# A change to a kernel

A Trainium2 kernel in raw Bass. Each change is traced through the code before it is run; then its result is given, and at the end why.

## The inputs

From the reference program:

~~~python
kernel_name = 'mk_flamingo_gated_d4_seqx_r8_20a6da'
~~~

The reference program's inputs, by name, type and shape:

~~~text
x: float32 [4, 256, 256]
ctx_1024: float32 [4, 256, 128]
fside_BxS2xS2_0: float32 [4, 256, 256]
g_xattn: float32 [4]
g_ffn: float32 [4]
L0_xattn_Wq: float32 [128, 128]
L0_xattn_bq: float32 [128]
L0_xattn_Wk: float32 [128, 128]
L0_xattn_bk: float32 [128]
L0_ffn_gate_W_packed: int32 [2048, 128]
L0_ffn_gate_scales: float32 [2048, 8]
L0_ffn_up_W_packed: int32 [2048, 128]
L0_ffn_up_scales: float32 [2048, 8]
L0_ffn_down_W_packed: int32 [256, 1024]
L0_ffn_down_scales: float32 [256, 64]
L1_ffn_Wr: float32 [16, 256]
L1_ffn_bias: float32 [16]
L1_ffn_Wg: float32 [16, 256, 128]
L1_ffn_Wu: float32 [16, 256, 128]
L1_ffn_Wd: float32 [16, 128, 256]
L1_ffn_sWg: float32 [256, 128]
L1_ffn_sWu: float32 [256, 128]
L1_ffn_sWd: float32 [128, 256]
L2_xattn_Wq: float32 [256, 256]
L2_xattn_bq: float32 [256]
L2_xattn_Wk: float32 [128, 256]
L2_xattn_bk: float32 [256]
L2_xattn_Wv: float32 [128, 256]
L2_xattn_bv: float32 [256]
L2_xattn_Wkv_dca: float32 [128, 512]
L2_xattn_bkv_dca: float32 [512]
L2_xattn_qn_w: float32 [16]
L2_xattn_qn_b: float32 [16]
L2_xattn_kn_w: float32 [16]
L2_xattn_kn_b: float32 [16]
L2_xattn_kn_dca_w: float32 [16]
L2_xattn_kn_dca_b: float32 [16]
L2_xattn_Wo: float32 [256, 256]
L2_xattn_bo: float32 [256]
L2_ffn_ln_w: float32 [256]
L2_ffn_ln_b: float32 [256]
L2_ffn_W1: float32 [1024, 256]
L2_ffn_b1: float32 [1024]
L2_ffn_W2: float32 [256, 1024]
L2_ffn_b2: float32 [256]
L3_xattn_in_proj_w: float32 [256, 128]
L3_xattn_conv_w: float32 [256, 1, 4]
L3_xattn_conv_b: float32 [256]
L3_xattn_x_proj_w: float32 [40, 256]
L3_xattn_dt_proj_w: float32 [256, 8]
L3_xattn_dt_proj_b: float32 [256]
L3_xattn_A_log: float32 [256, 16]
L3_xattn_D: float32 [256]
L3_ffn_gate_w: float32 [8, 256]
L3_ffn_gate_proj: float32 [8, 176, 256]
L3_ffn_up_proj: float32 [8, 176, 256]
L3_ffn_down_proj: float32 [8, 256, 176]
~~~

## The kernel

This version passes the check below. Parts that the changes do not touch are left out, as marked.

~~~python
from contextlib import ExitStack
import concourse.bass as bass
from concourse import mybir
P = 128
B, S, D, C = 4, 256, 256, 128
T = B * S
NT = T // P
KD = D // P
HALF = T // 2
TPH = HALF // P
LN_EPS = 1e-5
ROUND = 12582912.0
# ... lines 13 to 23 left out
class Steps:
    def __init__(self, eng, sem):
        self.eng, self.sem, self.n = eng, sem, 0
    def mark(self, ins):
        ins.then_inc(self.sem, 1)
        self.n += 1
    def settle(self):
        self.eng.wait_ge(self.sem, self.n)
# ... lines 32 to 34 left out
def build(nc, a, out):
    with ExitStack() as ctx:
        def sb(name, shape, dt=F32):
            return ctx.enter_context(nc.sbuf_tensor(name, shape, dt))
        s_out = ctx.enter_context(nc.semaphore("out_stored"))
        held = []
        def sem(name):
            held.append(nc.alloc_semaphore(name=name))
            return held[-1]
# ... lines 44 to 49 left out
        ps = ctx.enter_context(nc.psum_tensor("ps", [P, 8, 512], F32))
        psb = ps[:, :, :].rearrange("p b n -> p (b n)").bitcast(BF16).rearrange("p (b n) -> p b n", b=8)
        x = sb("x", [P, NT, D])
        h = sb("h", [P, NT, D])
        hT = sb("hT", [P, KD, T])
        ctxT = sb("ctxT", [P, T])
        yssm = sb("yssm", [P, KD, T])
        ident = sb("ident", [P, P])
        identb = sb("identb", [P, P], BF16)
        iota = sb("iota", [P, P])
        pcol = sb("pcol", [P, 1])
        cnt1 = sb("cnt1", [P, P])
        tri, ones = sb("tri", [P, P], BF16), sb("ones", [P, P], BF16)
        tg = sb("tg", [P, 8])
        lnst = sb("lnst", [P, NT, 6])
        lnmv = sb("lnmv", [P, NT, 2])
        lnsd = sb("lnsd", [P, 2, NT])
        dt_late, du_late = sb("dt_late", [P, KD, HALF]), sb("du_late", [P, KD, HALF])
        alog_late = sb("alog_late", [P, KD, 16])
        W1q = sb("W1q", [P, KD, 4 * D], BF16)
        W2q = sb("W2q", [P, 4 * D // P, D], BF16)
        regA = sb("regA", [P, 12288])
        g8 = sb("g8", [P, 8])
        rt3, rt7 = sb("rt3", [P, KD, 16]), sb("rt7", [P, KD, 8])
# ... lines 74 to 79 stand in the diff
        high = ExitStack()
        regC = high.enter_context(nc.sbuf_tensor("regC", [P, WORDS_C], F32, side="right"))
        class Arena:
            def __init__(self, *regs):
                self.regs = [[r, 0, r.shape[1]] for r in regs]
            def take(self, shape, dt=F32):
                n = 1
                for s in shape:
                    n *= s
                words = n if dt in (F32, I32, U32) else (n + 1) // 2
                words = (words + 7) // 8 * 8
                for r in self.regs:
                    if r[1] + words <= r[2]:
                        v = r[0][:, r[1]:r[1] + (n if dt in (F32, I32, U32) else n // 2)]
                        r[1] += words
                        break
                else:
                    raise ValueError(f"arena full for {shape}: {[(q[1], q[2]) for q in self.regs]}")
                if dt != F32:
                    v = v.bitcast(dt)
                if len(shape) > 1:
                    names = "abcde"[:len(shape)]
                    v = v.rearrange(f"p ({' '.join(names)}) -> p {' '.join(names)}",
                                    **{k: s for k, s in zip(names[1:], shape[1:])})
                return v
# ... lines 105 to 109 left out
        def norm_on_vector(dve, v, s_var, s_sd, s_h, interleave=False, src=x, dst=h):
# ... lines 111 to 116 left out
            nc.vector.tensor_scalar(lnsd[:, 0, :], lnmv[:, :, 1], LN_EPS, None, ALU.add).then_inc(s_var, 1)
            dve.wait_ge(s_sd, 1)
            v.link(nc.vector.reciprocal(lnsd[:, 0, :], lnsd[:, 1, :]))
            for t in range(NT):
# ... lines 121 to 124 left out
                nc.vector.tensor_scalar(o, i, lnmv[:, t, 0:1], lnsd[:, 0, t:t + 1],
                                        ALU.subtract, ALU.mult).then_inc(s_h, 1)
        def norm_on_scalar(act, s_var, s_sd):
            act.wait_ge(s_var, 1)
            nc.scalar.activation(lnsd[:, 1, :], lnsd[:, 0, :], ACT.Sqrt).then_inc(s_sd, 1)
        def turn_on_tensor(pe, src, bank0, s_src, src_at, s_turned, dst_psum=None, idn=None, after=None):
            pt = ps if dst_psum is None else dst_psum
# ... lines 132 to 141 left out
        def turned(bank, pt=None):
# ... lines 143 to 148 left out
        def load_packed(sp, s_pk):
            for i, nm in enumerate(("gate", "up", "down")):
                sp.dma_start(raw[i], a[f"L0_{nm}_pk"]).then_inc(s_pk[i], 16)
                for g in range(8):
                    sp.dma_start(scl[i][16 * g:16 * g + 16, :],
                                 a[f"L0_{nm}_sc"][g, :].partition_broadcast(16)).then_inc(s_pk[i], 16)
# ... lines 155 to 173 left out
        def stage0():
# ... lines 175 to 181 left out
            s_c, s_x, s_in = sem("s0_context"), sem("s0_x"), sem("s0_constants")
            s_var, s_sd, s_h = sem("s0_var"), sem("s0_sd"), sem("s0_h")
            s_proj, s_qk, s_en, s_mx = sem("s0_proj"), sem("s0_qk"), sem("s0_en"), sem("s0_mx")
            s_exp, s_att, s_hTp, s_hT = sem("s0_exp"), sem("s0_att"), sem("s0_hTp"), sem("s0_hT")
            s_pk = [sem(f"s0_pk{i}") for i in range(3)]
            s_aTp, s_aT, s_mix, s_v = sem("s0_aTp"), sem("s0_aT"), sem("s0_mix"), sem("s0_v")
            s_tg = sem("s0_gates")
            with nc.Block("stage0") as block:
                @block.sync
                def _(sp):
# ... lines 192 to 194 left out
                    sp.dma_start(ctxT[:, :], a["ctxT"]).then_inc(s_c, 16)
                    sp.dma_start(ident[:, :], a["ident"]).then_inc(s_in, 16)
                    sp.dma_start(g8[:, 0:4], a["g_xattn"].partition_broadcast(P)).then_inc(s_in, 16)
                    sp.dma_start(g8[:, 4:8], a["g_ffn"].partition_broadcast(P)).then_inc(s_in, 16)
                    load_packed(sp, s_pk)
                @block.scalar
                def _(act):
# ... lines 202 to 205 left out
                    for i, dst in enumerate((qT, kT)):
                        for hf in range(2):
                            act.wait_ge(s_proj, 2 * i + hf + 1)
                            nc.scalar.activation(dst[:, hf * HALF:(hf + 1) * HALF], ps[:, 2 * i + hf, :],
                                                 ACT.Identity, bias=bqk[:, i:i + 1]).then_inc(s_qk, 1)
                    for t in range(NT):
                        act.wait_ge(s_mx, t // 2 + 1)
                        nc.scalar.activation(att[:, t, :], ps[:, 4 + t // 2, (t % 2) * S:(t % 2 + 1) * S], ACT.Exp,
                                             bias=nmx[:, t:t + 1], accum_out=den[:, t:t + 1]).then_inc(s_exp, 1)
                    for i in range(NT // 2):
                        act.wait_ge(s_hTp, i + 1)
                        nc.scalar.copy(hT[:, :, i * 2 * P:(i + 1) * 2 * P], turned(i)).then_inc(s_hT, 1)
                @block.tensor
                def _(pe):
# ... lines 220 to 235 left out
                    pe.wait_ge(s_hT, NT // 2)
# ... lines 237 to 288 left out
        def stage1():
# ... lines 290 to 310 left out
            s_bc32, s_bcd, s_late, s_softp = sem("s1_bc32"), sem("s1_bc_stored"), sem("s1_late"), sem("s1_softplus")
            s_var, s_sd, s_h, s_hTp, s_hT = (sem("s1_" + n) for n in ("var", "sd", "h", "hTp", "hT"))
            s_gu, s_gel, s_itm, s_down, s_add, s_v = (sem("s1_" + n) for n in ("gu", "gel", "itm", "down", "add", "v"))
            s_b, s_c, s_bu, s_dA, s_ready, s_scan, s_hc, s_y = (
                sem("s1_" + n) for n in ("brow", "crow", "bu", "dA", "ready", "scan", "hc", "y"))
            s_w, s_xi, s_xc, s_u, s_z, s_xp, s_bcs, s_pre, s_e, s_dt, s_max, s_A, s_skip = (
                sem("m_" + n) for n in "w xi xc u z xp bcs pre e dt max A skip".split())
# ... lines 318 to 328 left out
            with nc.Block("stage1") as block:
                @block.sync
                def _(sp):
                    for dst, nm in ((in_w, "m_in"), (cw, "m_cw"), (alog, "m_alog"), (xp_w, "m_xp"),
                                    (dt_w[3 * NBC:3 * NBC + DTR, :], "m_dtw"), (self_[0:3 * NBC, :], "m_sel")):
                        sp.dma_start(dst, a[nm]).then_inc(s_w, 16)
# ... lines 335 to 338 left out
                def _(act):
                    def decays(g):
# ... lines 341 to 345 left out
                        for k in range(KD):
                            src = half(dt, k, hf).rearrange("p (b l) -> p b l", b=HB)[:, :, 1:S]
                            nc.scalar.activation(dA[:, g % RD, k, :, 1:S], src, ACT.Exp,
                                                 scale=alog[:, k, n:n + 1]).then_inc(s_dA, 1)
# ... lines 350 to 391 left out
                def _(pe):
                    def row(g, j):
                        hf, n = divmod(g, NST)
                        if g == 0:
                            pe.wait_ge(s_max, KD)
                        else:
                            pe.wait_ge((s_bu, s_hc)[j], g)
                        r = j * NST + n
                        nc.tensor.matmul(ps[:, 6 + j, :], selb[0:3 * NBC, r:r + 1].broadcast_to([3 * NBC, P]),
                                         bcs[0:3 * NBC, hf * HALF:(hf + 1) * HALF],
                                         start=True, stop=True).then_inc((s_b, s_c)[j], 1)
# ... lines 403 to 595 left out
        def stage2():
# ... lines 597 to 625 left out
            with nc.Block("stage2") as block:
# ... lines 627 to 631 left out
                def _(act):
# ... lines 633 to 638 left out
                    def scale_rows(r, src, tk, q):
                        act.wait_ge(s_rec, r + 1)
                        for t in range(NT // 2, NT):
                            nc.scalar.activation(q[:, t, :], src[:, t, :], ACT.Copy,
                                                 scale=tk[:, 2, t:t + 1]).then_inc(s_sc, 1)
# ... lines 644 to 665 left out
                def _(pe):
# ... lines 667 to 677 left out
                    for j in range(2):
                        pe.wait_ge(s_q, j + 1)
# ... lines 680 to 724 left out
                def _(dve):
# ... lines 726 to 751 left out
                    dve.wait_ge(s_hT, 4)
# ... lines 753 to 782 left out
                    nc.vector.tensor_tensor(tiles(wd2, S), tiles(ctxT[:, :], S),
                                            am2[:, 2, :].unsqueeze(2).broadcast_to([P, B, S]), ALU.mult).then_inc(s_as, 1)
# ... lines 785 to 801 left out
        def stage6():
            ar = Arena(regC)
            sil, gated = ar.take([NT, D]), ar.take([NT, D])
            s_var, s_sd, s_h, s_sil, s_gt, s_gP, s_v = (sem("s6_" + n) for n in ("var sd h sil gt gP v").split())
            with nc.Block("stage6") as block:
                @block.scalar
                def _(act):
                    norm_on_scalar(act, s_var, s_sd)
                    for t in range(NT):
                        act.wait_ge(s_h, t + 1)
# ... lines 812 to 836 left out
        s_w3, s_w7 = (ctx.enter_context(nc.semaphore(n)) for n in ("w3_loaded", "w7_loaded"))
        NE3, NE7, F7 = 16, 8, 176
        KD_SLOTS = 2 * T
        NC3, NC7 = NE3 + 1, NE7 * F7 // P
        UW = 6 * P
        UW3, NB3 = 4 * P + D, (KD_SLOTS + NE3 * (P - 1)) // P
        W3 = regB[:, 0:NC3 * UW3]
# ... lines 844 to 846 left out
        def load_w3(sp):
            src, rec = a["L1_w"], W3.rearrange("p (c n) -> p c n", n=UW3)
            for j in range(2):
                for k in range(KD):
                    sp.dma_start(rec[:, :, (2 * k + j) * P:(2 * k + j + 1) * P],
                                 src[:, :, (2 * j + k) * P:(2 * j + k + 1) * P]).then_inc(s_w3, 16)
            sp.dma_start(rec[:, :, 4 * P:], src[:, :, 4 * P:]).then_inc(s_w3, 16)
            sp.dma_start(rt3[:, :, :], a["L1_router"]).then_inc(s_w3, 16)
            sp.dma_start(bias3[:, :], a["L1_bias"].partition_broadcast(P)).then_inc(s_w3, 16)
# ... lines 856 to 872 left out
        def mx_limit(dst, tmp, am, s_done):
            nc.vector.tensor_tensor(dst, tmp, mx_wide(am, 2, tmp.shape[1]), ALU.min).then_inc(s_done, 1)
# ... lines 875 to 879 left out
        s_w5 = ctx.enter_context(nc.semaphore("w5_loaded"))
# ... lines 881 to 897 left out
        def turn_w5(pe, wq5, s_wq, s_wqT):
# ... lines 899 to 904 left out
            for k in range(FF // P):
                for o in range(KD):
                    c0 = (k % 4) * D + o * P
# ... lines 908 to 910 left out
        def keep_w5(act, s_wqT):
# ... lines 912 to 914 left out
            nc.scalar.copy(W2q[:, :, :].rearrange("p (b k) n -> p b (k n)", b=2), psb[:, 4:6, 0:FF])
        def moe_stage(tag, E, NC, W, router, gate_col, s_weights, loads, ar, parts, sel_name,
                      shared=False, bias=None, with_w5=False, store=False):
# ... lines 918 to 922 left out
            top, idx, idf, wk = ar.take([NT, 8]), ar.take([NT, 8], U32), ar.take([NT, 2]), ar.take([NT, 2])
# ... lines 924 to 926 left out
            if with_w5:
                raw5, wq5, tmp5, am5 = ar.take([2, KD * FF]), ar.take([2, KD * FF], BF16), ar.take([QW]), ar.take([3, QW // BLK])
                s_wq, s_wqT = sem(f"{tag}_wq"), sem(f"{tag}_wqT")
            (s_var, s_sd, s_h, s_hTp, s_hT, s_v, s_lg, s_ein, s_exp, s_comb, s_cTp, s_cT, s_gu, s_gel, s_itm, s_down,
             s_add, s_tw, s_hL, s_wH, s_wL, s_sl, s_sel, s_zero) = (sem(f"{tag}_" + n) for n in (
                 "var sd h hTp hT v lg ein exp comb cTp cT gu gel itm down add tw hL wH wL sl sel zero").split())
# ... lines 933 to 935 left out
            routed = lambda u: not (shared and u % NC == NC - 1)
            over = lambda v: v.unsqueeze(2).broadcast_to([P, NT, E])
            with nc.Block(tag) as block:
                @block.sync
                def _(sp):
# ... lines 941 to 946 stand in the diff
                            sp.dma_start(out.rearrange("b (h p) d -> p (b h) d", p=P)[:, hf * TPH:(hf + 1) * TPH, :],
                                         x[:, hf * TPH:(hf + 1) * TPH, :]).then_inc(s_out, 16)
                        sp.wait_ge(s_out, 32)
                @block.scalar
                def _(act):
                    def high_part(u):
# ... lines 953 to 956 left out
                        nc.scalar.copy(wP[HI][:, u % RING, :], W[:, u % NC, :]).then_inc(s_wH, 1)
                    for u in range(RING):
                        high_part(u)
                    norm_on_scalar(act, s_var, s_sd)
                    for i in range(NT // 2):
                        act.wait_ge(s_hTp, i + 1)
                        nc.scalar.copy(hT[:, :, i * 2 * P:(i + 1) * 2 * P], turned(2 + i)).then_inc(s_hT, 1)
                    act.wait_ge(s_ein, 1)
                    if shared:
# ... lines 966 to 976 left out
                    nc.scalar.copy(cS[0:KC, :], ps[0:KC, 6:8, :].rearrange("p b n -> p (b n)")).then_inc(s_cT, 1)
# ... lines 978 to 993 left out
                def _(pe):
                    turn_on_tensor(pe, h, 2, s_h, lambda t: t + 1, s_hTp)
                    pe.wait_ge(s_hT, NT // 2)
# ... lines 997 to 1002 left out
                    def products(u):
# ... lines 1004 to 1009 left out
                        for j in range(2):
                            for k in range(KD):
                                for n, (pw, ph) in enumerate(PRODUCTS):
                                    c0 = (2 * j + k) * P
# ... lines 1014 to 1054 left out
                def _(dve):
# ... lines 1056 to 1058 left out
                    for i in range(NT // 2):
                        dve.wait_ge(s_hT, i + 1)
# ... lines 1061 to 1113 left out
                    for u in range(NU):
# ... lines 1115 to 1124 left out
                                                ALU.subtract).then_inc(s_itm, 1)
                        if u == NC:
                            add_half(0)
# ... lines 1128 to 1133 stand in the diff
            fsize = [min(P, F - i * P) for i in range(FT)]
            GU = 2 * F
            DOWN = KD * GU
# ... lines 1137 to 1139 left out
            top, idx, idf, wk = ar.take([NT, 8]), ar.take([NT, 8], U32), ar.take([NT, 2]), ar.take([NT, 2])
# ... lines 1141 to 1163 left out
            if with_w5:
                raw5, wq5, tmp5, am5 = ar.take([2, KD * FF]), ar.take([2, KD * FF], BF16), ar.take([QW]), ar.take([3, QW // BLK])
                s_wq, s_wqT = sem(f"{tag}_wq"), sem(f"{tag}_wqT")
            NS = NT if shared else 0
            (s_var, s_sd, s_h, s_hTp, s_hT, s_v, s_lg, s_ein, s_exp, s_hrow, s_unit, s_both, s_rank, s_tokr, s_ohr, s_inv, s_eb, s_rid,
             s_xTp, s_xT, s_gu, s_sil, s_itm, s_iTp, s_iT, s_y, s_yo, s_x) = (sem(f"{tag}_" + n) for n in (
                 "var sd h hTp hT v lg ein exp hrow unit both rank tokr ohr inv eb rid "
                 "xTp xT gu sil itm iTp iT y yo x").split())
            s_got = [sem(f"{tag}_got{i}") for i in range(NG)]
            s_st = [sem(f"{tag}_stored{i}") for i in range(NY)]
            s_yk = [sem(f"{tag}_yk{i}") for i in range(NT)]
            over = lambda v: v.unsqueeze(2).broadcast_to([P, NT, E])
            xrows = out.rearrange("b (h p) d -> p (b h) d", p=P)
            with nc.Block(tag) as block:
                @block.sync
                def _(sp):
                    if with_w5:
                        load_w5(sp, raw5)
                    for i in range(2):
                        sp.wait_ge(s_h, NT // 2 * (i + 1))
                        sp.dma_start(h_rows.rearrange("(t p) d -> p t d", p=P)[:, i * NT // 2:(i + 1) * NT // 2, :],
                                     h[:, i * NT // 2:(i + 1) * NT // 2, :]).then_inc(s_hrow, 16)
                    for b in range(NB):
                        sp.wait_ge(s_yo, b + 1)
# ... lines 1188 to 1213 left out
                def _(act):
                    norm_on_scalar(act, s_var, s_sd)
                    for i in range(NT // 2):
                        act.wait_ge(s_hTp, i + 1)
                        nc.scalar.copy(hT[:, :, i * 2 * P:(i + 1) * 2 * P], turned(2 + i)).then_inc(s_hT, 1)
# ... lines 1219 to 1244 left out
                def _(pe):
                    turn_on_tensor(pe, h, 2, s_h, lambda t: t + 1, s_hTp)
                    pe.wait_ge(s_hT, NT // 2)
# ... lines 1248 to 1324 left out
                def _(dve):
# ... lines 1326 to 1440 left out
                    for t in range(NT):
                        dve.wait_ge(s_yk[t], 32)
                        if shared:
                            dve.wait_ge(s_x, t + 1)
                        v.link(nc.vector.scalar_tensor_tensor(x[:, t, :], yk[:, 0, t, :], wk[:, t, 0:1], x[:, t, :],
                                                              ALU.mult, ALU.add))
# ... lines 1447 to 1483 stand in the diff
            pvT = ar.take([2, 2 * S])
# ... lines 1485 to 1524 stand in the diff
                            sp.wait_ge(s_lhc, g - 1)
                        for j in range(2):
                            sp.dma_start(rows_l[:, g % 2, j, :], bc_rows[j * NST + n, HALF:T].partition_broadcast(P)
                                         ).then_inc(s_lrow[g % 2], 16)
                @block.gpsimd
                def _(pool):
                    c = ctxT[:, :].rearrange("p (b two n) -> p b two n", two=2, n=P)[:, :, 1, :]
                    nc.gpsimd.tensor_copy(ctxm[:, :, 0:NMAIN - P], c[:, :, 0:NMAIN - P]).then_inc(s_ctx, 1)
# ... lines 1533 to 1575 stand in the diff
                        pool.wait_ge(s_lhc, g + 1)
                        if g >= 1:
                            pool.wait_ge(s_ly, 16 * g)
                        nc.gpsimd.dma_start(yssm[:, :, HALF:T], hcl[:, g % 2], accum_op=ALU.add).then_inc(s_ly, 16)
                    pool.wait_ge(s_ly, 16 * NLATE)
                @block.scalar
                def _(act):
# ... lines 1583 to 1589 stand in the diff
                    def squares(b):
                        act.wait_ge(s_sqi, 2 * b + 2)
                        for i, src in enumerate((kview, groups(q))):
                            nc.scalar.activation(sq[:, i, :].rearrange("p (g d) -> p g d", d=HD),
                                                 src[:, NG * b:NG * (b + 1), :], ACT.Square).then_inc(s_sq, 1)
                    def roots(b):
                        act.wait_ge(s_qv, b + 1)
                        nc.scalar.activation(dev[:, b], st[:, 0], ACT.Sqrt).then_inc(s_qs, 1)
                    keep_kv(0)
                    keep_kv(1)
                    for i in range(NT // 2):
                        act.wait_ge(s_hTp, i + 1)
                        nc.scalar.copy(hT[:, :, i * 2 * P:(i + 1) * 2 * P], turned(4 + i)).then_inc(s_hT, 1)
# ... lines 1603 to 1611 left out
                    def evacuate(b, i, hf):
                        act.wait_ge(s_T, 3 * b + i + 1)
                        if i == 0 and b >= 2:
                            act.wait_ge(s_pv, NH // 2 * (b - 1))
                        dst = (k4T, q4T, q4T)[i]
                        blks = slice(hf * NBLK // 2, (hf + 1) * NBLK // 2)
                        nc.scalar.copy(flat(dst[:, b % 2, blks]), flat(ps[:, 2 * hf:2 * hf + 2, :])).then_inc(s_Te, 1)
                    def exponent(n):
# ... lines 1620 to 1622 left out
                        nc.scalar.activation(prob[:, n % 4, :], ps[:, 4 + n % 2, :], ACT.Exp, scale=SCALE4).then_inc(s_p, 1)
                    def evacuate_values(j):
                        act.wait_ge(s_pv, j + 1)
                        if j >= 2:
                            act.wait_ge(s_pt, j - 1)
                        nc.scalar.copy(pvT[0:VW, j % 2, :], ps[0:VW, 6 + j % 2, :]).then_inc(s_pe, 1)
                    def late_decays(g):
# ... lines 1630 to 1636 stand in the diff
                            src = dt_late[:, k, :].rearrange("p (b l) -> p b l", b=2)[:, :, 1:S]
                            nc.scalar.activation(dAl[:, g % 2, k, :, 1:S], src, ACT.Exp,
                                                 scale=alog_late[:, k, n:n + 1]).then_inc(s_ldA, 1)
                    decays_at = {at[0]: g for g, at in enumerate(LATE)}
                    for b in range(-1, B):
                        for slot in range(NH):
                            n = b * NH + slot + 1
                            if 0 <= n < NHB and b >= 0:
                                exponent(n)
                            if b >= 0 and b * NH + slot in decays_at:
                                late_decays(decays_at[b * NH + slot])
# ... lines 1648 to 1657 left out
                    for i in range(4):
                        act.wait_ge(s_oP, i + 1)
                        nc.scalar.copy(hT[:, :, i * 2 * P:(i + 1) * 2 * P], turned(i)).then_inc(s_oT, 1)
                @block.tensor
                def _(pe):
                    def project_kv(t):
# ... lines 1664 to 1687 stand in the diff
                        project_kv(2 * b + 1)
                        project_q(b)
                    def turn_heads(src, b):
                        for blk in range(NBLK):
                            for t in range(2):
                                c0 = (blk % 2) * S + t * P
                                m = nc.tensor.transpose(ps[:, blk // 2, c0:c0 + P],
                                                        flat(src[:, b % 2, t])[:, blk * P:(blk + 1) * P], ident[:, :])
                        m.then_inc(s_T, 1)
# ... lines 1697 to 1707 left out
                    def prepare(b, slot):
                        if slot == TK:
                            if b >= 1:
                                pe.wait_ge(s_Te, 6 * b)
                            pe.wait_ge(s_kp, b + 1)
                            turn_heads(kpad, b)
                        elif slot == TQ:
                            pe.wait_ge(s_Te, 6 * b + 2)
                            pe.wait_ge(s_qp, b + 1)
                            turn_heads(qpad, b)
                        elif MAX0 <= slot < MAX0 + 8:
                            if slot == MAX0:
                                pe.wait_ge(s_Te, 6 * b + 4)
# ... lines 1721 to 1724 left out
                    def scores(n):
                        b, hd = divmod(n, NH)
                        if hd == 0:
                            pe.wait_ge(s_Te, 6 * b + 6)
# ... lines 1729 to 1735 left out
                        m.then_inc(s_s2, 1)
                    def values(n):
                        b, hd = divmod(n, NH)
# ... lines 1739 to 1745 stand in the diff
                            m = nc.tensor.matmul(ps[0:VW, 6 + j % 2, (n % 2) * S:(n % 2 + 1) * S], vaug[:, 2 * b + kt, hd, :],
                                                 prob[:, n % 4, kt * S:(kt + 1) * S], start=kt == 0, stop=kt == 1)
                        if n % 2:
# ... lines 1749 to 1755 left out
                    pe.wait_ge(s_kve, NT)
                    pe.wait_ge(s_qe, 4)
                    for b in range(-1, B):
                        for slot in range(NH):
                            n = b * NH + slot
                            if b >= 0:
                                if n + 1 < NHB and slot + 1 < NH:
# ... lines 1763 to 1768 left out
                        if b + 1 < B:
                            scores((b + 1) * NH)
                    turn_values(NHB // 2 - 1)
# ... lines 1772 to 1777 stand in the diff
                                                 wo[:, k, :], start=k == 0, stop=k == KD - 1)
                        if t % 2:
                            m.then_inc(s_fin, 1)
                @block.vector
# ... lines 1782 to 1793 stand in the diff
                            v.mark(nc.vector.tensor_reduce(st[:, 1, i, :], src, AX.X, ALU.add))
                        v.settle()
                        v.link(nc.vector.tensor_scalar(st[:, 2], st[:, 1], 1.0 / HD, None, ALU.mult))
                        for i, src in both(b):
                            nc.vector.tensor_tensor(src, src, wide(st[:, 2, i, :]), ALU.subtract).then_inc(s_sqi, 1)
                    def variances(b):
                        dve.wait_ge(s_sq, 2 * b + 2)
                        v.link(nc.vector.tensor_reduce(st[:, 1].rearrange("p a g -> p (a g)"),
                                                       sq.rearrange("p a (g d) -> p (a g) d", d=HD), AX.X, ALU.add))
                        if b >= 1:
                            dve.wait_ge(s_qs, b)
                        nc.vector.tensor_scalar(st[:, 0], st[:, 1], 1.0 / HD, EPS4, ALU.mult, ALU.add).then_inc(s_qv, 1)
                    def scale_heads(b):
                        dve.wait_ge(s_qs, b + 1)
                        dve.wait_ge(s_sqi, 2 * b + 2)
                        v.link(nc.vector.reciprocal(dev[:, b], dev[:, b]))
                        for i, src in both(b):
# ... lines 1811 to 1817 stand in the diff
                                                           .broadcast_to([P, 2, NH, HD]), op))
                            v.mark(nc.vector.tensor_tensor(queries, queries, qn[:, row, :].unsqueeze(1)
                                                           .broadcast_to([P, NG, HD]), op))
                            v.settle()
                    def pads(b, which):
                        for src, pad, lo, his, s_done in (
                                (kview, kpad, HD, (0, 2 * HD), s_kp), (groups(q), qpad, 2 * HD, (0, HD), s_qp))[which:which + 1]:
                            dst = pad[:, b % 2].rearrange("p t g d -> p (t g) d").bitcast(F32R)
                            sv = src[:, 2 * b * NH:2 * (b + 1) * NH, :]
                            for c0 in his:
                                v.mark(nc.vector.tensor_copy(dst[:, :, c0:c0 + HD], sv))
                            v.settle()
                            nc.vector.tensor_tensor(dst[:, :, lo:lo + HD], sv, dst[:, :, 0:HD].bitcast(F32),
                                                    ALU.subtract).then_inc(s_done, 1)
                    def maxima(b, g):
# ... lines 1833 to 1835 left out
                        dst = nm[:, b % 2, t, h0:h0 + 4, :].rearrange("p (c j) d -> p j c d", j=2)
                        for j, (lo, hi) in enumerate(((0, NMAIN), (NMAIN, S))):
                            nc.vector.tensor_reduce(dst[:, :, :, j], sc[:, :, :, lo:hi], AX.X, ALU.max,
                                                    negate=True).then_inc(s_mx, 1)
                    def place_maxima(b):
                        dve.wait_ge(s_mx, 16 * (b + 1))
                        dst = qpad[:, b % 2].rearrange("p t g d -> p (t g) d").bitcast(F32R)
# ... lines 1843 to 1846 left out
                    def normalize(j):
                        b, pair = divmod(j, NH // 2)
                        dve.wait_ge(s_pt, j + 1)
                        pv = ps[:, 6 + j % 2, 0:4 * VW].rearrange("p (c d) -> p c d", d=HD + 1)
# ... lines 1851 to 1854 left out
                        dst = o[:, 2 * b:2 * b + 2, :].rearrange("p t (g d) -> p g t d", d=HD)[:, 2 * pair:2 * pair + 2]
                        nc.vector.tensor_tensor(dst, both[:, :, :, 0, :], both[:, :, :, 1, :], ALU.add).then_inc(s_o, 1)
# ... lines 1857 to 1883 left out
                    for b in range(-1, B):
                        for slot in range(NH):
                            n = b * NH + slot
# ... lines 1887 to 1902 left out
                            if b + 2 < B and step == 2 and b >= 0:
                                dve.wait_ge(s_T, 3 * (b + 1))
                            if b + 2 < B and step in ((2, 3) if b >= 0 else (1,)):
                                for which in ((step - 2,) if b >= 0 else (0, 1)):
                                    pads(b + 2, which)
# ... lines 1908 to 1913 stand in the diff
                        nc.vector.scalar_tensor_tensor(xb, q[:, 2 * i:2 * i + 2, :], tg[:, 2:3], xb, ALU.mult, ALU.add)
        def stage5():
            ar = Arena(regB, regC)
# ... lines 1917 to 1928 left out
            (s_var, s_sd, s_h, s_var2, s_sd2, s_h2, s_b, s_v, s_hw, s_hb, s_ra, s_rs, s_q1, s_q1P, s_q1T, s_y1, s_y1b,
             s_g1, s_q2, s_q2P, s_q2T, s_y2, s_x) = (
                sem("s5_" + n) for n in ("var sd h var2 sd2 h2 b v hw hb ra rs q1 q1P q1T y1 y1b g1 q2 q2P q2T y2 x").split())
            with nc.Block("stage5") as block:
                @block.sync
                def _(sp):
                    for dst, nm in ((lnw, "L2_lnw"), (lnb, "L2_lnb"), (b1, "L2_b1"), (b2, "L2_b2")):
                        sp.dma_start(dst, a[nm].partition_broadcast(P)).then_inc(s_b, 16)
                    load_w7(sp)
                @block.gpsimd
                def _(pool):
                    hbv = hb.rearrange("p (i n) -> p i n", n=2 * D)
                    row = lambda w: w.unsqueeze(1).broadcast_to([P, 2, D])
                    def affine(i):
                        pool.wait_ge(s_h2, 2 * i + 2)
                        hp = h[:, 2 * i:2 * i + 2, :]
                        nc.gpsimd.tensor_tensor(hp, hp, row(lnw), ALU.mult).then_inc(s_hw, 1)
# ... lines 1946 to 1956 left out
                def _(act):
# ... lines 1958 to 1960 left out
                    for i in range(4):
                        act.wait_ge(s_q1P, i + 1)
                        nc.scalar.copy(q1T[:, :, i * 2 * P:(i + 1) * 2 * P], turned(4 + i, psb)).then_inc(s_q1T, 1)
# ... lines 1964 to 2012 left out
                def _(dve):
                    v = Steps(dve, s_v)
                    norm_on_vector(dve, v, s_var, s_sd, s_h, dst=rb)
                    dve.wait_ge(s_h, NT)
# ... lines 2017 to 2055 left out
        def float32r_parts(tag, sel_columns):
            held_parts = ExitStack()
            def part(name, shape):
                return held_parts.enter_context(nc.sbuf_tensor(f"{name}_{tag}", shape, F32R, side="right"))
# ... lines 2060 to 2068 left out
        with (nc.sbuf_tensor("k4T", [P, 2, NBLK, S], F32R) as k4T,
              nc.sbuf_tensor("q4T", [P, 2, NBLK, S], F32R) as q4T,
              nc.sbuf_tensor("regD", [P, WORDS_B - 4 * NBLK * S], F32) as regD):
            stage4(k4T, q4T, regD)
        regB = low.enter_context(nc.sbuf_tensor("regB2", [P, WORDS_B], F32))
# ... lines 2074 to 2150 left out
~~~

## The check

Each version is built for the chip and then run in the instruction-level simulator with its race detector on. The run must end, and the outputs must be finite and agree with the reference within bounds. A version can fail by a data race, a semaphore race, a deadlock, NaN or inf, wrong values, a read of memory that it has not written, or a refusal by the build. The simulator fills memory that was never written with NaN and refuses most reads of bytes that still belong to an earlier tile.

## Change 1, to the kernel above

~~~diff
--- before.py
+++ after.py
@@ -74,6 +74,7 @@
         h_rows = nc.dram_tensor("h_rows", (T, D), F32).ap()
         y_rows = nc.dram_tensor("y_rows", (31 * P, D), F32).ap()
         bias3 = sb("bias3", [P, 16])
+        qn, kn, mask = sb("qn", [P, 2, 16]), sb("kn", [P, 2, 2, 16]), sb("mask4", [P, 2, 2])
         WORDS_B = WORDS_C = 13056
         low = ExitStack()
         regB = low.enter_context(nc.sbuf_tensor("regB", [P, WORDS_B], F32))
@@ -941,6 +942,7 @@
                     sp.dma_start(sel[0:KC, :], a[sel_name]).then_inc(s_sl, 16)
                     if with_w5:
                         load_w5(sp, raw5)
+                        load_w4(sp)
                     if store:
                         for hf in range(2):
                             sp.wait_ge(s_add, hf + 1)
@@ -1128,6 +1130,22 @@
                         if with_w5:
                             quantize_w5(dve, v, u, raw5, wq5, tmp5, am5, s_wq)
                     add_half(1)
+        s_w4 = ctx.enter_context(nc.semaphore("w4_loaded"))
+        NDCA = 16
+        NMAIN = S - NDCA
+        EARLY4 = 4 * D + 2 * D + 2 * 2 * D + D
+        REST_C = WORDS_C - EARLY4
+        early4 = Arena(regC[:, REST_C:])
+        wq4, wkv4, wdca4 = early4.take([KD, D]), early4.take([2 * D]), early4.take([2 * D])
+        brow4, bqrow4 = early4.take([2, 2 * D]), early4.take([D])
+        def load_w4(sp):
+            one = lambda nm, n: a[nm].partition_broadcast(n)
+            for dst, src in ((wkv4, a["q4_wkv"]), (wdca4, a["q4_wdca"]), (brow4[0:1, 0, :], one("q4_bkv", 1)),
+                             (brow4[0:1, 1, :], one("q4_bdca", 1)), (wq4, a["q4_wq"]), (bqrow4[0:1, :], one("q4_bq", 1)),
+                             (mask[:, :, :], a["q4_mask"]), (qn[:, :, :], one("q4_qn", P)), (kn[:, 0], one("q4_kn", P)),
+                             (kn[0:NMAIN - P, 1], one("q4_kn", NMAIN - P)), (kn[NMAIN - P:P, 1], one("q4_kd", NDCA))):
+                sp.dma_start(dst, src).then_inc(s_w4, 16)
+        LOADS4 = 11
         def sparse_moe(tag, E, F, NB, W, WE, router, gate_col, s_weights, loads, ar, shared=False, bias=None,
                        with_w5=False, store=False):
             FT = -(-F // P)
@@ -1447,37 +1465,34 @@
                         nc.vector.scalar_tensor_tensor(x[:, t, :], yk[:, 1, t, :], wk[:, t, 1:2], x[:, t, :],
                                                        ALU.mult, ALU.add).then_inc(s_x, 1)
         def stage3():
-            sparse_moe("stage3", NE3, P, NB3, W3, UW3, rt3, 5, s_w3, 7, Arena(regA, regC), shared=True, bias=bias3,
+            sparse_moe("stage3", NE3, P, NB3, W3, UW3, rt3, 5, s_w3, 7, Arena(regA, regC[:, 0:REST_C]), shared=True, bias=bias3,
                        with_w5=True)
-        NH, HD, NDCA = 16, 16, 16
+        NH, HD = 16, 16
         HPAD = 2 * HD
         SCALE4, EPS4 = HD ** -0.5, 1e-6
-        NMAIN = S - NDCA
         VW = 2 * (HD + 1)
         HC, KS, KA = 64, 3 * HD, 3 * HD + 4
         HPB = P // HC
         NBLK = NH // HPB
         def stage4(k4T, q4T, regD):
-            ar = Arena(regA, regD, regC)
+            ar = Arena(regA, regD, regC[:, 0:WORDS_C - 7 * T])
             qpad, kpad = ar.take([2, 2, NH, HC]), ar.take([2, 2, NH, HC])
-            kv = ar.take([NT, 2 * D])
+            kv = ar.take([NT, D])
             q = ar.take([NT, D])
             NG = 2 * NH
-            late = ar.take([7 * T])
+            late = regC[:, WORDS_C - 7 * T:]
             dAl = late[:, 0:2 * T].rearrange("p (r k b l) -> p r k b l", r=2, k=KD, b=2)
             rows_l = late[:, 2 * T:4 * T].rearrange("p (r j n) -> p r j n", r=2, j=2)
             dBl = late[:, 4 * T:5 * T].rearrange("p (k n) -> p k n", k=KD)
             hcl = late[:, 5 * T:7 * T].rearrange("p (r k n) -> p r k n", r=2, k=KD)
-            early = Arena(late)
+            early = Arena(late[:, 0:7 * T - EARLY4])
             sq = early.take([2, NG * HD])
             vaug = ar.take([NT, NH, VW])
             prob = ar.take([4, 2 * S])
-            wq, wkv, wdca, wo = early.take([KD, D]), early.take([2 * D]), early.take([2 * D]), ar.take([KD, D])
+            wo = ar.take([KD, D])
             ctxm, ctxd = early.take([B, P]), early.take([B, P])
-            bkv = early.take([2, 2 * D])
-            bq, bo = early.take([D]), ar.take([D])
-            qn, kn = ar.take([2, HD]), ar.take([2, 2, HD])
-            mask = ar.take([2, 2])
+            ind = early.take([3, P])
+            bo = ar.take([D])
             st = early.take([3, 2, NG])
             dev = ar.take([B, 2, NG])
             rz = ar.take([8])
@@ -1485,40 +1500,28 @@
             nm = ar.take([2, 2, NH, 2])
             o = h
             part = cnt1[:, :].rearrange("p (c d) -> p c d", d=HD)
-            (s_var, s_sd, s_h, s_hTp, s_hT, s_wk, s_w, s_v, s_q, s_qe, s_kv, s_kve, s_kb, s_qv, s_qs, s_sqi, s_sq, s_kp, s_qp, s_T, s_Te,
+            (s_var, s_sd, s_h, s_hTp, s_hT, s_ind, s_w, s_v, s_q, s_qe, s_kv, s_kve, s_vp, s_qv, s_qs, s_sqi, s_sq, s_kp, s_qp, s_T, s_Te,
              s_s1, s_mx, s_qm, s_s2, s_p, s_pv, s_pe, s_pt, s_o, s_oP, s_oT, s_fin, s_ctx, s_va) = (
-                sem("s4_" + n) for n in ("var sd h hTp hT wk w v q qe kv kve kb qv qs sqi sq kp qp T Te s1 mx qm s2 p pv pe pt o oP oT "
+                sem("s4_" + n) for n in ("var sd h hTp hT ind w v q qe kv kve vp qv qs sqi sq kp qp T Te s1 mx qm s2 p pv pe pt o oP oT "
                                          "fin ctx va").split())
             s_lrow = [sem(f"s4_late_rows{i}") for i in range(2)]
             s_ldA, s_lbu, s_lscan, s_lhc, s_ly, s_lzero = (sem("s4_late_" + n) for n in "dA bu scan hc y zero".split())
             groups = lambda w: w.rearrange("p t (g d) -> p (t g) d", d=HD)
-            kview = kv.rearrange("p t (g d) -> p (t g) d", d=HPAD)[:, :, 0:HD]
+            kview = groups(kv)
             wide = lambda c: c.unsqueeze(2).broadcast_to([P, NG, HD])
             NHB = B * NH
-            NSET, NVB = 2 + 8 + 4, 4
+            NSET, NVB = 2 + 8 + 4 + 1, 3
             TK, TQ, MAX0, TM = 0, 2, 4, 13
             def flat(v):
                 return v.rearrange("p a b -> p (a b)")
             with nc.Block("stage4") as block:
                 @block.sync
                 def _(sp):
-                    sp.dma_start(wkv, a["q4_wkv"]).then_inc(s_wk, 16)
-                    sp.dma_start(wdca, a["q4_wdca"]).then_inc(s_wk, 16)
-                    sp.dma_start(mask, a["q4_mask"]).then_inc(s_w, 16)
-                    sp.dma_start(wq, a["q4_wq"]).then_inc(s_w, 16)
-                    row = lambda nm: a[nm].partition_broadcast(P)
-                    sp.dma_start(bkv[:, 0, :], row("q4_bkv")).then_inc(s_w, 16)
-                    sp.dma_start(bkv[0:NMAIN - P, 1, :], a["q4_bkv"].partition_broadcast(NMAIN - P)).then_inc(s_w, 16)
-                    sp.dma_start(bkv[NMAIN - P:P, 1, :], a["q4_bdca"].partition_broadcast(NDCA)).then_inc(s_w, 16)
-                    sp.dma_start(bq, row("q4_bq")).then_inc(s_w, 16)
-                    sp.dma_start(bo, row("q4_bo")).then_inc(s_w, 16)
-                    sp.dma_start(qn, row("q4_qn")).then_inc(s_w, 16)
-                    sp.dma_start(kn[:, 0], row("q4_kn")).then_inc(s_w, 16)
-                    sp.dma_start(kn[0:NMAIN - P, 1], a["q4_kn"].partition_broadcast(NMAIN - P)).then_inc(s_w, 16)
-                    sp.dma_start(kn[NMAIN - P:P, 1], a["q4_kd"].partition_broadcast(NDCA)).then_inc(s_w, 16)
+                    sp.dma_start(bo, a["q4_bo"].partition_broadcast(P)).then_inc(s_w, 16)
                     sp.dma_start(wo, a["q4_wo"]).then_inc(s_w, 16)
                     sp.wait_ge(s_qs, B)
-                    sp.wait_ge(s_kb, 3 * B)
+                    sp.wait_ge(s_kve, NT)
+                    sp.wait_ge(s_qe, B)
                     for g in range(NLATE):
                         n = NST - NLATE + g
                         if g >= 2:
@@ -1533,43 +1536,26 @@
                     nc.gpsimd.memset(ctxm[:, :, NMAIN - P:P], 0.0).then_inc(s_ctx, 1)
                     nc.gpsimd.memset(ctxd[:, :, 0:NMAIN - P], 0.0).then_inc(s_ctx, 1)
                     nc.gpsimd.tensor_copy(ctxd[:, :, NMAIN - P:P], c[:, :, NMAIN - P:P]).then_inc(s_ctx, 1)
+                    nc.gpsimd.memset(ind[0:1, 0, :], 1.0).then_inc(s_ind, 1)
+                    for r, (lo, hi) in ((1, (0, NMAIN - P)), (2, (NMAIN - P, P))):
+                        nc.gpsimd.memset(ind[0:1, r, lo:hi], 1.0).then_inc(s_ind, 1)
+                        rest = (hi, P) if lo == 0 else (0, lo)
+                        nc.gpsimd.memset(ind[0:1, r, rest[0]:rest[1]], 0.0).then_inc(s_ind, 1)
+                    nc.gpsimd.memset(vaug[:, 0::2, :, HD + 1:2 * HD + 1], 0.0).then_inc(s_va, 1)
                     for v_ in (qpad, kpad):
                         nc.gpsimd.memset(v_.rearrange("p a t g d -> p (a t g) d")[:, :, KS:HC], 0.0).then_inc(s_va, 1)
-                    pool.wait_ge(s_va, 2)
-                    pool.wait_ge(s_w, 16 * 12)
+                    pool.wait_ge(s_va, 3)
+                    pool.wait_ge(s_w4, 16 * LOADS4)
                     for t in range(2):
                         for j in range(4):
                             ones = kpad[:, :, t, :, KS + j]
                             nc.gpsimd.tensor_scalar(ones, ones, mask[:, t, j % 2:j % 2 + 1], None, ALU.add).then_inc(s_va, 1)
-                    pool.wait_ge(s_va, 10)
+                    pool.wait_ge(s_va, 11)
                     for par in range(2):
                         for j in range(2):
                             c0 = j * (HD + 1) + HD
                             ones = kpad[:, 0, par, :, KS + j].unsqueeze(1).broadcast_to([P, NT // 2, NH])
                             nc.gpsimd.tensor_copy(vaug[:, par::2, :, c0], ones).then_inc(s_va, 1)
-                    def add_biases(b):
-                        for t in (2 * b, 2 * b + 1):
-                            pool.wait_ge(s_kve, t + 1)
-                            nc.gpsimd.tensor_tensor(kv[:, t, :], kv[:, t, :], bkv[:, t % 2, :], ALU.add).then_inc(s_kb, 1)
-                        pool.wait_ge(s_qe, b + 1)
-                        nc.gpsimd.tensor_tensor(q[:, 2 * b:2 * b + 2, :], q[:, 2 * b:2 * b + 2, :],
-                                                bq.unsqueeze(1).broadcast_to([P, 2, D]), ALU.add).then_inc(s_kb, 1)
-                    def place_values(b):
-                        pool.wait_ge(s_kb, 3 * (b + 1))
-                        for t in (2 * b, 2 * b + 1):
-                            for j in range(2):
-                                mk = mask[:, t % 2, j:j + 1]
-                                src = kv[:, t, :].rearrange("p (g d) -> p g d", d=HPAD)[:, :, HD:HPAD]
-                                c0 = j * (HD + 1)
-                                nc.gpsimd.tensor_scalar(vaug[:, t, :, c0:c0 + HD], src, mk, None,
-                                                        ALU.mult).then_inc(s_va, 1)
-                    add_biases(0)
-                    add_biases(1)
-                    place_values(0)
-                    add_biases(2)
-                    add_biases(3)
-                    for b in range(1, B):
-                        place_values(b)
                     pool.wait_ge(s_qs, B)
                     nc.gpsimd.memset(dAl[:, :, :, :, 0:1].rearrange("p r k b l -> p (r k b) l"), 0.0).then_inc(s_lzero, 1)
                     for g in range(NLATE):
@@ -1583,7 +1569,14 @@
                     norm_on_scalar(act, s_var, s_sd)
                     def keep_kv(t):
                         act.wait_ge(s_kv, t + 1)
-                        nc.scalar.copy(kv[:, t, :], ps[:, t % 4, :]).then_inc(s_kve, 1)
+                        both_ = ps[:, t % 4, :].rearrange("p (g d) -> p g d", d=HPAD)
+                        for j in range(1 + t % 2):
+                            if t == 0 and j == 0:
+                                act.wait_ge(s_w4, 16 * LOADS4)
+                            c0 = j * (HD + 1)
+                            nc.scalar.activation(vaug[:, t, :, c0:c0 + HD], both_[:, :, HD:HPAD], ACT.Copy,
+                                                 scale=mask[:, t % 2, j:j + 1]).then_inc(s_vp, 1)
+                        nc.scalar.copy(kv[:, t, :].rearrange("p (g d) -> p g d", d=HD), both_[:, :, 0:HD]).then_inc(s_kve, 1)
                     def keep_q(b):
                         act.wait_ge(s_q, b + 1)
                         nc.scalar.copy(flat(q[:, 2 * b:2 * b + 2, :]), ps[:, 4 + b, :]).then_inc(s_qe, 1)
@@ -1630,7 +1623,6 @@
                         n = NST - NLATE + g
                         if g == 0:
                             act.wait_ge(s_qs, B)
-                            act.wait_ge(s_kb, 3 * B)
                         if g >= 2:
                             act.wait_ge(s_lscan, g - 1)
                         for k in range(KD):
@@ -1664,24 +1656,29 @@
                         if t >= 4:
                             pe.wait_ge(s_kve, t - 3)
                         if t % 2 == 0:
-                            m = nc.tensor.matmul(ps[:, t % 4, :], ctxT[:, t * P:(t + 1) * P], wkv, start=True, stop=True)
+                            nc.tensor.matmul(ps[:, t % 4, :], ctxT[:, t * P:(t + 1) * P], wkv4, start=True, stop=False)
+                            m = nc.tensor.matmul(ps[:, t % 4, :], ind[0:1, 0, :], brow4[0:1, 0, :], start=False, stop=True)
                         else:
-                            nc.tensor.matmul(ps[:, t % 4, :], ctxm[:, t // 2, :], wkv, start=True, stop=False)
-                            m = nc.tensor.matmul(ps[:, t % 4, :], ctxd[:, t // 2, :], wdca, start=False, stop=True)
+                            nc.tensor.matmul(ps[:, t % 4, :], ctxm[:, t // 2, :], wkv4, start=True, stop=False)
+                            nc.tensor.matmul(ps[:, t % 4, :], ctxd[:, t // 2, :], wdca4, start=False, stop=False)
+                            for r in range(2):
+                                m = nc.tensor.matmul(ps[:, t % 4, :], ind[0:1, 1 + r, :], brow4[0:1, r, :], start=False,
+                                                     stop=r == 1)
                         m.then_inc(s_kv, 1)
                     def project_q(b):
                         pe.wait_ge(s_hT, b + 1)
                         for t in (2 * b, 2 * b + 1):
+                            o_ = ps[:, 4 + b, (t % 2) * D:(t % 2 + 1) * D]
                             for k in range(KD):
-                                m = nc.tensor.matmul(ps[:, 4 + b, (t % 2) * D:(t % 2 + 1) * D],
-                                                     hT[:, k, t * P:(t + 1) * P], wq[:, k, :], start=k == 0, stop=k == KD - 1)
+                                nc.tensor.matmul(o_, hT[:, k, t * P:(t + 1) * P], wq4[:, k, :], start=k == 0, stop=False)
+                            m = nc.tensor.matmul(o_, ind[0:1, 0, :], bqrow4[0:1, :], start=False, stop=True)
                         m.then_inc(s_q, 1)
-                    pe.wait_ge(s_wk, 32)
+                    pe.wait_ge(s_w4, 16 * LOADS4)
+                    pe.wait_ge(s_ctx, 4)
+                    pe.wait_ge(s_ind, 5)
                     project_kv(0)
-                    pe.wait_ge(s_ctx, 4)
                     project_kv(1)
                     turn_on_tensor(pe, h, 4, s_h, lambda t: t + 1, s_hTp)
-                    pe.wait_ge(s_w, 16 * 12)
                     project_q(0)
                     for b in range(1, B):
                         project_kv(2 * b)
@@ -1739,7 +1736,8 @@
                         j = n // 2
                         pe.wait_ge(s_p, n + 1)
                         if hd == 0:
-                            pe.wait_ge(s_va, NSET + NVB * (b + 1))
+                            pe.wait_ge(s_va, NSET)
+                            pe.wait_ge(s_vp, NVB * (b + 1))
                         if n % 2 == 0 and j >= 2:
                             pe.wait_ge(s_o, j - 1)
                         for kt in range(2):
@@ -1772,6 +1770,7 @@
                     pe.wait_ge(s_o, NHB // 2)
                     turn_on_tensor(pe, o, 0, None, None, s_oP)
                     pe.wait_ge(s_oT, 4)
+                    pe.wait_ge(s_w, 32)
                     for t in range(NT):
                         for k in range(KD):
                             m = nc.tensor.matmul(ps[:, 4 + t // 2, (t % 2) * D:(t % 2 + 1) * D], hT[:, k, t * P:(t + 1) * P],
@@ -1782,12 +1781,13 @@
                 def _(dve):
                     v = Steps(dve, s_v)
                     norm_on_vector(dve, v, s_var, s_sd, s_h)
-                    dve.wait_ge(s_w, 16 * 12)
+                    dve.wait_ge(s_w4, 16 * LOADS4)
                     dve.wait_ge(s_va, NSET)
                     def both(b):
                         return [(i, src[:, NG * b:NG * (b + 1), :]) for i, src in enumerate((kview, groups(q)))]
                     def center_heads(b):
-                        dve.wait_ge(s_kb, 3 * (b + 1))
+                        dve.wait_ge(s_kve, 2 * (b + 1))
+                        dve.wait_ge(s_qe, b + 1)
                         if b >= 1:
                             dve.wait_ge(s_qv, b)
                         for i, src in both(b):
@@ -1811,7 +1811,7 @@
                             v.mark(nc.vector.tensor_tensor(src, src, wide(dev[:, b, i, :]), ALU.mult))
                         v.settle()
                     def affine_heads(b):
-                        keys = kv[:, 2 * b:2 * b + 2, :].rearrange("p t (g d) -> p t g d", d=HPAD)[:, :, :, 0:HD]
+                        keys = kv[:, 2 * b:2 * b + 2, :].rearrange("p t (g d) -> p t g d", d=HD)
                         queries = both(b)[1][1]
                         for row, op in ((0, ALU.mult), (1, ALU.add)):
                             v.mark(nc.vector.tensor_tensor(keys, keys, kn[:, :, row, :].unsqueeze(2)
@@ -1908,6 +1908,7 @@
                     normalize(NHB // 2 - 1)
                     for i in range(4):
                         dve.wait_ge(s_fin, i + 1)
+                        dve.wait_ge(s_w, 32)
                         xb = x[:, 2 * i:2 * i + 2, :]
                         v.link(nc.vector.tensor_tensor(q[:, 2 * i:2 * i + 2, :], ps[:, 4 + i, :].rearrange("p (t n) -> p t n", t=2),
                                                        bo.unsqueeze(1).broadcast_to([P, 2, D]), ALU.add))
~~~

### Trace

Step 1. Hunks in order.
- Lines 74-79: `qn`, `kn`, `mask` become permanent SBUF tensors.
- Line 941: `load_w4(sp)` is added under `if with_w5:` in a sync block.
- Lines 1128-1149: adds semaphore `s_w4`, `EARLY4`, `REST_C`, a tail of `regC` holding `wq4`, `wkv4`, `wdca4`, `brow4`, `bqrow4`, the function `load_w4`, and `LOADS4 = 11`.
- Line 1447 on: `stage3` gets `regC[:, 0:REST_C]`. In `stage4`, `kv` halves, `early` shrinks, `ind` is added, and `s_wk`/`s_kb` give way to `s_ind`/`s_vp`. `NSET` is 15 and `NVB` is 3.
- Stage 4 sync: eleven loads leave, `bo` and `wo` stay, waits change.
- Stage 4 Pool: `ind` memsets and one `vaug` memset come in; the bias and value work goes out.
- Stage 4 ACT: `keep_kv` writes `vaug` with mask scales.
- Stage 4 PE: bias rows become K=1 matmuls into banks `t % 4` and `4 + b`; waits on `s_w4`, `s_ctx`, `s_ind`, and later `s_vp` and `s_w`.
- Stage 4 DVE: waits on `s_w4`, `s_kve`, `s_qe`, `s_w`.

Step 2. SBUF space. In words: `x`, `h`, `hT`, `yssm` 8192; `ctxT` 1024; `ident`, `identb`, `iota`, `pcol`, `cnt1`, `tri`, `ones`, `tg` 585; `lnst`, `lnmv`, `lnsd` 80; `dt_late`, `du_late` 2048; `alog_late` 32; `W1q`, `W2q` 2048; `regA` 12288; `regB` and `regC` 26112. That is 52409. The small `g8`, `rt3`, `rt7`, `bias3` add 72 and the new three add 100, giving 52581 words or 210324 bytes before padding. The usable space is about 208 KiB. The margin is about 2,500 bytes, less padding and less lines 44 to 49, which are left out. The growth itself is about 416 bytes, so nothing printed overflows.

Step 3. Tail of `regC`. `EARLY4 = 1024 + 512 + 1024 + 256 = 2816`. The takes are 512 + 512 + 512 + 1024 + 256 = 2816, an exact fit. `REST_C` is 10240. The takes of `stage3` are partly left out, so whether its smaller arena still suffices cannot be summed.

Step 4. Stage 4 arenas. `regA`: 4096 + 4096 + 2048 + 2048 = 12288, full. `regD` has 13056 - 8192 = 4864 words: `vaug` 4352 and `wo` 512 fill it. `regC` part has 5888: `prob` 2048, `bo` 256, `dev` 256, `rz` 8, `nm` 128, `pvT` 1024 come to 3720. `early` has 7168 - 2816 = 4352, with `sq` 1024, `ctxm` and `ctxd` 1024, `ind` 384, `st` 192 making 2624. All fit, and the early buffers do not touch the weight tail at late words 4352 to 7168.

Step 5. Who fills the weights, and does `s_w4` reach its target? `load_w4` issues `wkv4`, `wdca4`, `brow4` row 0, `brow4` row 1, `wq4`, `bqrow4`, `mask`, `qn`, and three pieces of `kn`: eleven loads, 176 in total. The constant agrees, provided that the function is called once.

Step 6. Where is it called? The added call stands after `sp.dma_start(sel[0:KC, :], a[sel_name])`, whose function is `def moe_stage(tag, E, NC, W, ...)`. Stage 3, however, runs `sparse_moe("stage3", ..., with_w5=True)`. The sync block of `sparse_moe` is printed: `if with_w5:` then `load_w5(sp, raw5)`, followed directly by `for i in range(2):` and `sp.wait_ge(s_h, NT // 2 * (i + 1))`. No `load_w4` is there. Could a hunk have added it? The offset is +18 after the hunk at 1128 and the next hunk is `-1447 ... +1465`, still +18, so nothing between them changed. The left-out unchanged lines cannot name a function that did not exist before.

Step 7. Could another `moe_stage` call supply it? That call would need `with_w5=True` and would need to run before stage 4. The W5 quantisation happens in `stage3`, through `sparse_moe`. No printed line calls `moe_stage`; the drivers ahead of stage 4, at 2060 to 2068, are left out, but a second W5 load ahead of stage 4 has no printed basis. Stage 4 itself holds no load on `s_w4`. The semaphore therefore stays at 0.

Step 8. Follow stage 4. Tensor begins with `pe.wait_ge(s_w4, 16 * LOADS4)`, needing 176. Pool stops after its memsets at the same wait. Vector finishes `norm_on_vector` and stops there too. Scalar's `keep_kv(0)` waits `s_kv` >= 1, which only Tensor raises. Sync waits `s_qs` >= 4. All five engines stand still. Every reader of the unwritten tail is behind the wait, so no NaN is read first.

Step 9. Remaining counts. `s_va`: 1 + 2 = 3, plus 8 is 11, plus 4 is 15 = `NSET`. `s_vp`: one for an even tile, two for an odd tile, 3 per batch = `NVB`. The unwritten second half of even tiles, columns 17 to 32, is zeroed by `vaug[:, 0::2, :, HD + 1:2 * HD + 1]`, and this memset comes before `s_va` reaches 3. `s_ind` is 1 + 4 = 5; `s_ctx` is 4; `s_w` is 2 loads, 32.

Step 10. New operands. The bias matmuls run with `start=False` after the group's first `start=True` on the same columns, so they add, as the Trainium skill's PSUM page states for matmuls without `first_mm` where the bit is set. The two q groups in one bank run one after the other, each finished before the second clears the bits, so neither loses its sum. Pool touches only SBUF.

Step 11. Removed `s_kb` waits. Late writes by sync now follow `s_qs`, `s_kve` and `s_qe`; evacuation of all projections means that `ind`, `ctxm` and the weights have been read. Pool's `memset` of `dAl` follows `s_qs` at 4, reached only after `center_heads` has passed `s_kve` and `s_qe`. This suspicion closes.

Step 12. Ranking. The missing call leaves `s_w4` at 0 on every schedule, and stage 4 should stall at its first Tensor wait. A build refusal over the smaller stage 3 arena would come earlier, yet no printed total shows one. The forecast is a deadlock.

Verdict before the run: it deadlocks (chance of passing: 4 in 100).

### Result

The version deadlocked.

~~~text
DeadlockException: Deadlock detected!
simulate(): machine quiescent with 17 timeline(s) still parked — deadlock:
  core 0 I-4552: parked on SemWait { wait: SyncWait { sync_type: semaphore, id: 119, ant_name: Some("s4_qs"), wait_mode: sem_ge_imm, wait_value: Some(4), wait_reg: None }, receive_overhead_ns: 0 }
  core 0 I-4606: parked on SemWait { wait: SyncWait { sync_type: semaphore, id: 104, ant_name: Some("w4_loaded"), wait_mode: sem_ge_imm, wait_value: Some(176), wait_reg: None }, receive_overhead_ns: 35 }
  core 0 I-4665: parked on SemWait { wait: SyncWait { sync_type: semaphore, id: 115, ant_name: Some("s4_kv"), wait_mode: sem_ge_imm, wait_value: Some(1), wait_reg: None }, receive_overhead_ns: 4 }
[cut]
~~~

## Trying a fix

Step 6 found it: `load_w4(sp)` stands in `moe_stage`, while `stage3` runs `sparse_moe`. I-4606 therefore waits for 176 on `w4_loaded`; I-4665 (`s4_kv`, 1) and I-4552 (`s4_qs`, 4) wait behind Tensor's own wait on that semaphore. The message is cut. The call must move to the `with_w5` branch of `sparse_moe`.

~~~diff
--- before.py
+++ after.py
@@ -943,5 +943,4 @@
                     if with_w5:
                         load_w5(sp, raw5)
-                        load_w4(sp)
                     if store:
                         for hf in range(2):
@@ -1198,4 +1197,5 @@
                     if with_w5:
                         load_w5(sp, raw5)
+                        load_w4(sp)
                     for i in range(2):
                         sp.wait_ge(s_h, NT // 2 * (i + 1))
~~~

Eleven loads of 16 now bring `s_w4` to 176 during stage 3, six of them into a tail that `regC[:, 0:REST_C]` keeps out of that stage's arena. The counts of stage 4 then close: 15 for `s_va`, 3 per batch for `s_vp`. The new risk is what the deadlock hid: the bias matmuls, the masked copies into `vaug` and the reuse of the tail by `late` have never run. Their waits look complete, so a pass is likely. Chance of passing: 87 in 100.

The patched version passed the check.

The run confirms the cause and the counts of stage 4; the patched version was not run on a chip. The patch cures the fault: the loads are now issued in stage 3, as the change intended. It adds no wait, gives up nothing of the change, and no printed line shows another place to mend. The removal of the call from `moe_stage` was not tested alone, so its need is not proven.

## Why change 1 failed

The rule, from the code, is that a wait for 176 needs eleven executed DMAs of 16 each. Before the change, the sync block of stage 4 issued its own loads, two on `s_wk` and twelve on `s_w`, so no call in another stage could be missing. A chip would hang too (not run): the Trainium skill's page on hangs lists an unsatisfiable semaphore wait as a cause.

The trace in hindsight. The forecast was right, and by the real cause: step 6 decided it, and step 8 followed the stall to the waits that the message shows. Step 1 is false in "eleven loads leave": thirteen `dma_start` lines are removed from stage 4 and `bo` is issued again, so twelve leave; `load_w4` has eleven because the bias loads were regrouped. Step 7 rested on the unprinted drivers; the deadlock settles that nothing else supplied the increments. Step 3 left the smaller stage 3 arena unsummed, and step 2 left lines out of its total; that the patched version passed settles both.

To carry over. When loads move to an earlier stage behind a new semaphore, find the function that this stage really calls and check that the issuing call stands there, where two similar builders take the same flag. Count the executed increments, not the loads in the helper's body.
